# A change to a kernel

A Trainium2 kernel in raw Bass. Each change is traced through the code before it is run; then its result is given, and at the end why.

## The inputs

From the reference program:

~~~python
kernel_name = 'mk_early_fusion_d2_tok_img1024_r4_dbd7f9'
~~~

The reference program's inputs, by name, type and shape:

~~~text
x: float32 [16, 96, 96, 3]
txt: float32 [16, 77, 256]
L0_tok_W_proj: float32 [256, 768]
L0_tok_b_proj: float32 [256]
L0_tok_pos_emb: float32 [36, 256]
L0_attn_qkv_w: float32 [256, 768]
L0_attn_qkv_b: float32 [768]
L0_attn_out_w: float32 [256, 256]
L0_attn_out_b: float32 [256]
L0_ffn_up: float32 [8, 512, 256]
L0_ffn_gate: float32 [8, 512, 256]
L0_ffn_down: float32 [8, 256, 512]
L0_ffn_router: float32 [8, 256]
L0_ffn_w_up_s: float32 [512, 256]
L0_ffn_w_gate_s: float32 [512, 256]
L0_ffn_w_down_s: float32 [256, 512]
L1_attn_in_proj_w: float32 [512, 256]
L1_attn_in_proj_b: float32 [512]
L1_attn_conv_w: float32 [256, 1, 4]
L1_attn_conv_b: float32 [256]
L1_attn_x_proj_w: float32 [96, 256]
L1_attn_x_proj_b: float32 [96]
L1_attn_dt_proj_w: float32 [256, 64]
L1_attn_dt_proj_b: float32 [256]
L1_attn_A_log: float32 [1, 16]
L1_attn_D_param: float32 [256]
L1_attn_out_proj_w: float32 [256, 256]
L1_attn_out_proj_b: float32 [256]
L1_attn_skip_proj_w: float32 [256, 256]
L1_attn_skip_proj_b: float32 [256]
L1_ffn_clip_x: float32 [1]
L1_ffn_clip_down: float32 [1]
L1_ffn_w_gate: float32 [704, 256]
L1_ffn_w_up: float32 [704, 256]
L1_ffn_w_down: float32 [256, 704]
~~~

## The kernel

This version passes the check below. Parts that the changes do not touch are left out, as marked.

~~~python
from contextlib import ExitStack
import numpy as np
import concourse.bass as bass
from concourse import mybir
F32 = mybir.dt.float32
BF16 = mybir.dt.bfloat16
I32 = mybir.dt.int32
ALU = mybir.AluOpType
ACT = mybir.ActivationFunctionType
AX = mybir.AxisListType
P = 128
B, IMG, TXT, D = 16, 36, 77, 256
S = IMG + TXT
# ... lines 14 to 16 left out
KT = D // P
PATCH = 768
PK = PATCH // P
HEADS, HD = 16, 16
QUADS = HEADS // 4
# ... lines 22 to 38 left out
S4 = S + S % 2
# ... lines 40 to 53 left out
C_ID, C_MQ, C_MK, C_UP = 0, 128, 128 + S, 128 + 2 * S
C_REP = C_UP + S
# ... lines 56 to 61 left out
NCONST = C_RES8 + EXPERTS
class Seq:
    def __init__(self, eng, sem, base=0):
        self.eng, self.sem, self.base, self.n = eng, sem, base, 0
    def done(self, instruction):
        instruction.then_inc(self.sem, 1)
        self.n += 1
    def wait(self):
        self.eng.wait_ge(self.sem, self.base + self.n)
    def step(self, instruction):
        self.done(instruction)
        self.wait()
def build(nc, a, out):
    ctx = ExitStack()
    with ctx:
        def sb(name, shape, dt=F32):
            return ctx.enter_context(nc.sbuf_tensor(name, shape, dt))
        def sem(name):
            return ctx.enter_context(nc.semaphore(name))
        ps = ctx.enter_context(nc.psum_tensor("ps", [P, 8, 512], F32))
        resid = sb("resid", [S, B, D])
        const = sb("const", [P, NCONST])
# ... lines 84 to 96 left out
        ident = const[:, C_ID:C_ID + P]
# ... lines 98 to 111 left out
            def take(self, shape, parts=P):
                v = view(self.store, self.at, shape, parts)
                self.at += int(np.prod(shape))
                assert self.at <= self.store.shape[1], self.at
                return v
        pl = Place(arena)
# ... lines 118 to 122 left out
        pl = Place(work)
        qk_w = pl.take((KT, 2 * KT, P))
        qk_b = pl.take((2 * KT,))
        v_w = pl.take((KT, D))
        v_b = pl.take((D,), S)
# ... lines 128 to 143 stand in the diff
        attn_n = pl.take((D,), S)
        attn_nT = pl.take((KT, S))
        assert pl.at <= WORK - D
# ... lines 147 to 151 left out
        qz = view(xT2_flat, 0, (KT, 2, S))
        kz = view(xT2_flat, 2 * KT * S, (KT, 2, S))
        pl = Place(work)
# ... lines 155 to 177 left out
        xg = [pl.take((D,)) for _ in range(2)]
        xgT = [pl.take((KT, ETILE)) for _ in range(2)]
        e_gate = [pl.take((HID,)) for _ in range(2)]
        e_h = [pl.take((HID,)) for _ in range(2)]
        e_hT = pl.take((HT, ETILE))
        e_y = [pl.take((D,)) for _ in range(2)]
        w_int = [pl.take((D // 2,), 88).bitcast(BF16) for _ in range(2)]
        slots_in = nc.dram_tensor("slots_in", (SLOTS, D), F32).ap()
        slots_out = nc.dram_tensor("slots_out", (SLOTS, D), F32).ap()
        pl = Place(sh_w)
# ... lines 188 to 203 left out
        pl = Place(xT2_flat)
# ... lines 205 to 207 left out
        pl = Place(arena)
# ... lines 209 to 211 left out
        silu_res = [pl.take((KT, N)) for _ in range(2)]
        xc = [pl.take((KT, N)) for _ in range(2)]
# ... lines 214 to 218 left out
        bc3 = [pl.take((N // 2,), 96).bitcast(BF16) for _ in range(2)]
        sp_abs = pl.take((KT, N))
        sp_relu = pl.take((KT, N))
        delta = [pl.take((KT, N)) for _ in range(2)]
        dx = [pl.take((KT, N)) for _ in range(2)]
        drive = [pl.take((2, KT, N)) for _ in range(2)]
        state = [pl.take((2, KT, N)) for _ in range(2)]
        c_all = [pl.take((STATES, N)) for _ in range(2)]
        read = [pl.take((2, KT, N)) for _ in range(2)]
# ... lines 228 to 236 left out
        pl = Place(arena)
        hid = pl.take((FT, T), FP)
        f_gate = [pl.take((FG * S,), FP) for _ in range(4)]
        f_up = [pl.take((FG * S,), FP) for _ in range(2)]
# ... lines 241 to 250 left out
        answer_f = [pl.take((D,), S) for _ in range(2)]
        xqf = [pl.take((4, D), S) for _ in range(2)]
        xqb = [pl.take((4 * D // 2,), S).bitcast(BF16).rearrange("p (b d) -> p b d", b=4) for _ in range(2)]
# ... lines 254 to 257 left out
        cast_done, pool_set = sem("cast_done"), sem("pool_set")
        tok_ps, tokT_ready, tokback_ps, img_ready = sem("tok_ps"), sem("tokT_ready"), sem("tokback_ps"), sem("img_ready")
        stats_done, dve_ln, act_ln = sem("stats_done"), sem("dve_ln"), sem("act_ln")
        xn_ready, xnT_ps, xT_ready = sem("xn_ready"), sem("xnT_ps"), sem("xT_ready")
        qk_ps, qk_ready, v_ps, v_ready = sem("qk_ps"), sem("qk_ready"), sem("v_ps"), sem("v_ready")
        score_ps, negmax_ready, nmT_ps = sem("score_ps"), sem("negmax_ready"), sem("nmT_ps")
# ... lines 264 to 272 stand in the diff
        logits_ps, route, chosen_ready, counts_ps, slots_ready = (sem("logits_ps"), sem("route"), sem("chosen_ready"),
                                                                 sem("counts_ps"), sem("slots_ready"))
        sgate_ps, sup_ps, sgate_ready, sh_ready = sem("sgate_ps"), sem("sup_ps"), sem("sgate_ready"), sem("sh_ready")
# ... lines 276 to 280 left out
        ssm_in, aneg_done, diag_done, pick_done, pads_zero = (sem("ssm_in"), sem("aneg_done"), sem("diag_done"), sem("pick_done"),
# ... lines 282 to 294 left out
        f_step, xn4_ready, amax_ready, amaxT_ps, scale_ready, scale_ps = (sem("f_step"), sem("xn4_ready"), sem("amax_ready"),
# ... lines 296 to 307 left out
        def _(sp):
            for part in range(PK // 2):
                k = slice(2 * part, 2 * part + 2)
# ... lines 311 to 314 left out
            sp.dma_start(const[:, :], a["const"]).then_inc(const_in, 16)
            sp.dma_start(resid[IMG:S, :, :], a["txt"].rearrange("b s d -> s b d")).then_inc(txt_in, 16)
            for dst, name in ((qk_w, "qk_w"), (qk_b, "qk_b"), (v_w, "v_w"), (o_w, "o_w"), (head_mask, "head_mask")):
                sp.dma_start(dst, a[name]).then_inc(attn_in, 16)
            for dst, name in ((v_b, "v_b"), (o_b, "o_b")):
                sp.dma_start(dst[0:SROWS], a[name].broadcast_to([SROWS, D])).then_inc(attn_in, 16)
                sp.dma_start(dst[SROWS:S], a[name]).then_inc(attn_in, 16)
            for c, name in enumerate(("clip_x", "clip_h")):
                sp.dma_start(clips[:, c:c + 1], a[name].broadcast_to([P, 1])).then_inc(clip_in, 16)
            for dst, name in ((router_w[:, :, :], "router_w"), (sh_w[:, :], "sh_w")):
                sp.dma_start(dst, a[name]).then_inc(moe_in, 16)
            sp.wait_ge(pool_set, 1)
            sp.dma_start(slots_in.rearrange("(t p) d -> p t d", p=P),
                         zero.unsqueeze(1).broadcast_to([P, ETILES, D])).then_inc(slots_zeroed, 16)
# ... lines 329 to 332 left out
            def load_tile(j, par, first):
                if not first:
# ... lines 335 to 344 left out
            for dst, name in ((in_w, "in_w"), (in_b, "in_b"), (conv_w, "conv_w"), (conv_b, "conv_b"), (rank_w, "rank_w"),
                              (rank_b, "rank_b"), (bc_w, "bc_w"), (bc_b, "bc_b"), (dt_w, "dt_w"), (dt_b, "dt_b"),
                              (d_par, "d_par"), (out_w, "out_w"), (skip_w, "skip_w"), (outskip_b, "outskip_b")):
                sp.dma_start(dst, a[name]).then_inc(ssm_in, 16)
            sp.dma_start(raw_d, a["f_down"]).then_inc(ffn_d_in, 16)
            sp.dma_start(a_neg, a["a_log"].broadcast_to([P, STATES])).then_inc(ssm_in, 16)
            with sp.Fori(0, (ETILES - 2) // 2) as i:
# ... lines 352 to 357 left out
            for g in range(GROUPS):
# ... lines 359 to 364 left out
                sp.dma_start(c_all[par], c_rows[par].unsqueeze(0).broadcast_to([P, STATES, N])).then_inc(c_in[par], 16)
            for n in range(B // 2):
                sp.wait_ge(final_ready, 2 * n + 2)
                for rows in (slice(0, SROWS), slice(SROWS, S)):
                    sp.dma_start(out[2 * n:2 * n + 2, rows].rearrange("b s d -> s b d"), resid[rows, 2 * n:2 * n + 2, :]).then_inc(out_done, 16)
            sp.wait_ge(out_done, 16 * B)
        def pool_attention(pool):
            def spread_keys(b):
                pool.wait_ge(qk_ready, b + 1)
                pool.tensor_tensor(kz, qkT[:, KT:2 * KT, :].unsqueeze(2).broadcast_to([P, KT, 2, S]),
                                   head_mask.unsqueeze(1).unsqueeze(3).broadcast_to([P, KT, 2, S]), ALU.mult).then_inc(kz_ready, 1)
            def spread_queries(b):
                pool.tensor_tensor(qz, qkT[:, 0:KT, :].unsqueeze(2).broadcast_to([P, KT, 2, S]),
                                   head_mask.unsqueeze(1).unsqueeze(3).broadcast_to([P, KT, 2, S]), ALU.mult).then_inc(qz_ready, 1)
            def add_bias(b):
                pool.wait_ge(xn_ready, b + 1)
                pool.wait_ge(kz_ready, b + 1)
                pool.wait_ge(qz_ready, b + 1)
# ... lines 383 to 389 stand in the diff
                add_bias(b)
        def pool_ffn(pool):
            pool.sem_inc(hid_odd, 2)
            with pool.Fori(0, FG) as g:
# ... lines 394 to 400 left out
        def pool_ssm(pool):
            def split(g, par):
                pool.wait_ge(proj_ready, 4 * g + 4)
                mid, low = slice(32, 64), slice(64, 96)
                pool.tensor_tensor(bc_rest[low, :], bc[low, :], bc_hi[low, :], ALU.subtract).then_inc(bc_step, 1)
                pool.tensor_tensor(bc_mid[low, :], bc[low, :], bc_hi[low, :], ALU.subtract).then_inc(bc_step, 1)
                pool.tensor_tensor(bc3[par][mid, :], bc[mid, :], bc_hi[mid, :], ALU.subtract).then_inc(bc3_ready, 1)
                pool.wait_ge(bc_step, 2 * g + 2)
                pool.tensor_tensor(bc3[par][low, :], bc_rest[low, :], bc_mid[low, :], ALU.subtract).then_inc(bc3_ready, 1)
            def step(g, par, c_loads, more=True):
                for c in range(CHUNKS):
                    k = g * CHUNKS + c
                    kp = c % 2
                    if more and c == 5:
                        pool.wait_ge(pair_ready, k)
                        split(g + 1, 1 - par)
                        pool.wait_ge(bc3_ready, 2 * g + 4)
                    if c == 0:
                        pool.wait_ge(c_in[par], c_loads)
                    pool.wait_ge(state_ready, 2 * k + 4)
                    pool.wait_ge(read_used, k + 1)
                    pool.tensor_tensor(read[kp], state[kp], c_all[par][:, 2 * c:2 * c + 2, :].unsqueeze(2).broadcast_to([P, 2, KT, N]), ALU.mult)\
                        .then_inc(read_ready, 1)
                    pool.wait_ge(read_ready, k + 3)
                    pool.tensor_tensor(read[kp][:, 0], read[kp][:, 0], read[kp][:, 1], ALU.add).then_inc(pair_ready, 1)
# ... lines 426 to 428 left out
            split(0, 0)
            pool.wait_ge(bc3_ready, 2)
            step(0, 0, 16)
            with pool.Fori(0, (GROUPS - 2) // 2) as i:
                for half in range(2):
                    step(2 * i + 1 + half, 1 - half, 16 * i + 16 + 16 * half)
            step(GROUPS - 1, 1, 16 * (GROUPS // 2), more=False)
        @block.gpsimd
        def _(pool):
            pool.memset(zero, 0.0).then_inc(pool_set, 1)
            pool.memset(onesf[:, :], 1.0).then_inc(pool_set, 1)
            pool.memset(round_at[:, 0:1], ROUND).then_inc(pool_set, 1)
# ... lines 441 to 447 stand in the diff
            pool.wait_ge(xn2_ready, B)
            for b in range(B):
                pool.indirect_dma_start(slots_in, bass.IndirectOffsetOnAxis(ap=slot[:, b:b + 1], axis=0), xn2[:, b, :], None).then_inc(scattered, 16)
# ... lines 451 to 461 left out
        def act_rstd(act, turn, seqs=slice(0, B), load=True):
# ... lines 463 to 466 left out
            act.wait_ge(act_ln, 2 * turn + 1)
            act.activation(lnt[:, 3, seqs], lnt[:, 3, seqs], ACT.Exp, scale=-0.5).then_inc(act_ln, 1)
        def act_attention(act):
# ... lines 470 to 479 stand in the diff
                    act.activation(probs[:, r], ps[0:S, 3 + r, 0:4 * S].rearrange("p (j s) -> p j s", j=4),
                                   ACT.Exp, scale=1.0 / float(HD) ** 0.5).then_inc(probs_ready, 1)
            def outputs(b):
                act.wait_ge(av_ps, b + 1)
                act.activation(attn, ps[:, 7, 0:QUADS * S].rearrange("p (r s) -> p r s", r=QUADS), ACT.Copy).then_inc(attn_copied, 1)
            def turn_back(b):
# ... lines 486 to 504 stand in the diff
            for pair in range(B // 2):
                act.wait_ge(tokback_ps, pair + 1)
                act.activation(resid[0:IMG, 2 * pair:2 * pair + 2, :],
                               ps[0:IMG, 4 + pair % 4, :].rearrange("p (b d) -> p b d", b=2), ACT.Copy).then_inc(img_ready, 1)
        def act_router(act):
            for b in range(B):
# ... lines 511 to 513 left out
                act.activation(xT2[:, :, b * S:(b + 1) * S], ps[:, ROUTER_BANKS[b % 4], 0:KT * S].rearrange("p (k s) -> p k s", k=KT), ACT.Copy).then_inc(xT2_ready, 1)
        def act_shared(act):
            with act.Fori(0, (4 * HT) // 2) as i:
# ... lines 517 to 521 left out
        def act_experts(act):
            def turn(j, par):
                act.wait_ge(xgT_ps, j + 1)
                act.activation(xgT[par], ps[:, 0, 0:KT * ETILE].rearrange("p (k s) -> p k s", k=KT), ACT.Copy).then_inc(xgT_ready, 1)
# ... lines 526 to 528 left out
            def hidden(j):
                act.wait_ge(ehT_ps, j + 1)
                act.activation(e_hT, ps[:, 5, :].rearrange("p (m s) -> p m s", m=HT), ACT.Copy).then_inc(ehT_ready, 1)
            act.wait_ge(xgT_ps, 1)
            act.activation(xgT[0], ps[:, 0, 0:KT * ETILE].rearrange("p (k s) -> p k s", k=KT), ACT.Copy).then_inc(xgT_ready, 1)
            act.wait_ge(xgT_ps, 2)
            act.activation(xgT[1], ps[:, 0, 0:KT * ETILE].rearrange("p (k s) -> p k s", k=KT), ACT.Copy).then_inc(xgT_ready, 1)
            gate(0, 0)
            def step(j, par, weights):
                gate(j + 1, 1 - par)
                hidden(j)
                turn(j + 2, par)
                if weights:
                    act_weights(act, j - 4)
# ... lines 543 to 547 left out
            with act.Fori(2, 2 + FT) as i:
# ... lines 549 to 553 left out
        def act_weights(act, w):
            act.wait_ge(wqT_ps, w + 1)
            act.activation(guq[:, :, bass.ds(w * FP, FP)], psb(7)[:, 0:KT * FP].rearrange("p (k i) -> p k i", k=KT), ACT.Copy).then_inc(wqT_ready, 1)
        def act_weights_down(act):
            for n in range(4):
                act.wait_ge(wqT_ps, 2 * FT + n + 1)
                act.activation(dq[:, 2 * n:2 * n + 2, :], ps[0:FP, 1 + n, :].rearrange("p (m d) -> p m d", m=2), ACT.Copy).then_inc(wqT_ready, 1)
        def act_ffn(act):
# ... lines 562 to 567 left out
            def turn_x(g):
                for k in range(KT):
                    act.wait_ge(xqT_ps, KT * g + k + 1)
                    act.activation(xqT[:, k, g * 4 * S:(g + 1) * 4 * S].rearrange("p (b s) -> p b s", b=4),
                                   psb(2 * (g % 2) + k)[:, 0:4 * S4].rearrange("p (b s) -> p b s", b=4)[:, :, 0:S], ACT.Copy).then_inc(xqT_ready, 1)
# ... lines 573 to 580 left out
            with act.Fori(0, FG // 2) as turn:
                for m2 in range(2 * FT):
# ... lines 583 to 588 left out
                    if m % 2 == 1:
                        act.wait_ge(fup_ps, g * FT + m + 1)
                        act.activation(f_up[m // 2 % 2], ps[0:FP, 2 * pair + 1, 0:4 * S], ACT.Copy, scale=uscale[:, m:m + 1]).then_inc(fup_ready, 1)
# ... lines 592 to 603 left out
        def act_ssm(act):
            def turn(g, par):
                act.wait_ge(x3T_ps, g + 1)
                act.activation(x3T[par], ps[:, 0, 0:KT * N].rearrange("p (k s) -> p k s", k=KT), ACT.Copy).then_inc(x3T_ready, 1)
# ... lines 608 to 624 left out
            def projections(g, par, first=False):
# ... lines 626 to 629 left out
                for dst, rows in ((bc, 96), (bc_hi, 96), (bc3[par], 32)):
                    act.activation(dst[0:rows, :], ps[0:rows, 0, N:2 * N], ACT.Identity, bias=bc_b[0:rows, :]).then_inc(proj_ready, 1)
# ... lines 632 to 650 left out
            def step(g, par, more=True, before=True, turn_next=True):
                for c in range(CHUNKS):
                    if c < CHUNKS - 1:
                        decays(g, c + 1, par)
                    elif more:
                        decays(g + 1, 0, 1 - par)
                    if not before and c == OPENING:
                        pad(1)
                    if more:
                        if c == AT_SILU:
                            silus(g + 1, 1 - par)
                        if c == AT_RANK_OUT:
                            projections(g + 1, 1 - par)
                        if c == AT_SOFTPLUS:
                            softplus(g + 1)
                    elif c == 3:
                        act_rstd(act, 5, EARLY_SEQS, load=False)
                    if turn_next:
                        if c == AT_TURN:
                            turn(g + 2, par)
                        if c == AT_PAD:
                            pad(g + 2)
# ... lines 673 to 690 left out
        def _(act):
# ... lines 692 to 704 left out
        def dve_layernorm(dve, turn, seqs=slice(0, B)):
            q = Seq(dve, dve_ln, LN_OPS * turn)
            me, qe, mo, qo = (stats[:, seqs, k] for k in (1, 2, 4, 5))
            q.done(dve.tensor_tensor(lnt[:, 0, seqs], me, mo, ALU.add))
            q.done(dve.tensor_tensor(lnt[:, 1, seqs], me, mo, ALU.subtract))
# ... lines 710 to 723 left out
        def dve_tokens(dve):
            dve.wait_ge(const_in, 16)
            dve.tensor_copy(identb[:, :], ident).then_inc(cast_done, 1)
            for m, c in ((mask_q, C_MQ), (mask_k, C_MK)):
                dve.tensor_copy(m[:, :], const[0:S, c:c + S]).then_inc(cast_done, 1)
            dve.tensor_copy(upperb[:, :], const[0:S, C_UP:C_UP + S]).then_inc(cast_done, 1)
# ... lines 730 to 734 left out
            for m in range(KT):
                for c in range(2):
                    dve.wait_ge(tok_ps, 2 * m + c + 1)
                    h = B // 2 * IMG
                    dve.tensor_tensor(tokT[:, m, c * h:(c + 1) * h].rearrange("p (b n) -> p b n", n=IMG),
                                      ps[:, 2 * m + c, 0:h].rearrange("p (b n) -> p b n", n=IMG),
                                      pos[:, m, :].unsqueeze(1).broadcast_to([P, B // 2, IMG]), ALU.add).then_inc(tokT_ready, 1)
# ... lines 742 to 746 left out
        def dve_attention(dve):
            def normalise(b, first=False):
                if not first:
                    dve.wait_ge(xnT_ps, b)
                dve.tensor_scalar(xn, resid[:, b, :], mean[:, bass.ds(b, 1)], rstd[:, bass.ds(b, 1)], ALU.subtract, ALU.mult).then_inc(xn_ready, 1)
            def queries_keys(b):
# ... lines 753 to 779 stand in the diff
                dve.reciprocal(rsum, heads[:, :, HD:HD + 1]).then_inc(rsum_ready, 1)
                dve.wait_ge(rsum_ready, b + 1)
                dve.tensor_tensor(attn_n.rearrange("p (h e) -> p h e", h=HEADS), heads[:, :, 0:HD],
                                  rsum.broadcast_to([S, HEADS, HD]), ALU.mult).then_inc(attn_ready, 1)
            def add_resid(b):
                dve.wait_ge(oproj_ps, b + 1)
                dve.wait_ge(bias_added, b + 1)
# ... lines 787 to 814 stand in the diff
                dve_xn2(dve, b)
            weigh(B - 1)
            for b in range(TAIL_SEQS, B - 1):
# ... lines 818 to 822 left out
        def dve_xn2(dve, b):
            dve.tensor_scalar(xn2[:, b, :], resid[:, b, :], mean[:, b:b + 1], rstd[:, b:b + 1], ALU.subtract, ALU.mult).then_inc(xn2_ready, 1)
        def dve_router(dve):
# ... lines 826 to 829 left out
            q = Seq(dve, route)
            q.step(dve.tensor_copy(logits, ps[0:S, 7, 0:B * EXPERTS].rearrange("p (b e) -> p b e", b=B)))
            q.step(dve.tensor_reduce(rtop, logits, AX.X, ALU.max))
            q.step(dve.tensor_tensor(rpick, logits, rtop.broadcast_to([S, B, EXPERTS]), ALU.is_equal))
            e8 = const[0:S, C_E8:C_E8 + EXPERTS].unsqueeze(1).broadcast_to([S, B, EXPERTS])
            q.step(dve.tensor_tensor(rpick, rpick, e8, ALU.mult))
            q.step(dve.tensor_reduce(rtop, rpick, AX.X, ALU.min))
            q.step(dve.tensor_tensor(chosen, rtop.broadcast_to([S, B, EXPERTS]), e8, ALU.is_equal))
            assert q.n == CHOICE_OPS
            dve.tensor_copy(chosenb[:, :, :], chosen).then_inc(chosen_ready, 1)
        def dve_slots(dve):
            q = Seq(dve, route, CHOICE_OPS)
# ... lines 842 to 844 left out
            q.step(dve.tensor_tensor_scan(summed.rearrange("p e b -> p (e b)"), const[0:S, C_RES:C_RES + EXPERTS * B],
                                          total.rearrange("p e b -> p (e b)"), 0.0, ALU.mult, ALU.add))
            q.step(dve.tensor_tensor(etiles, summed[:, :, B - 1:B].broadcast_to([S, EXPERTS, NK128]),
                                     const[0:S, C_K128:C_K128 + NK128].unsqueeze(1).broadcast_to([S, EXPERTS, NK128]), ALU.is_gt))
            q.step(dve.tensor_reduce(ecount, etiles, AX.X, ALU.add))
            q.step(dve.tensor_tensor_scan(esum, const[0:S, C_RES8:C_RES8 + EXPERTS], ecount, 0.0, ALU.mult, ALU.add))
            q.done(dve.tensor_tensor(ebase, esum, ecount, ALU.subtract))
            q.done(dve.tensor_tensor(summed, summed, total, ALU.subtract))
            q.step(dve.tensor_tensor(tile_ge, const[0:S, C_TILE:C_TILE + ETILES].unsqueeze(2).broadcast_to([S, ETILES, EXPERTS]),
                                     esum.unsqueeze(1).broadcast_to([S, ETILES, EXPERTS]), ALU.is_ge))
            q.step(dve.tensor_reduce(tile_e, tile_ge, AX.X, ALU.add))
            q.done(dve.tensor_scalar(tile_expert[:, :], tile_e[0:1, :], float(EXPERTS - 1), None, ALU.min))
            q.step(dve.scalar_tensor_tensor(out=summed, in0=ebase.unsqueeze(2).broadcast_to([S, EXPERTS, B]), scalar=float(ETILE),
# ... lines 858 to 862 left out
        def dve_shared(dve):
# ... lines 864 to 875 left out
            with dve.Fori(1, 4) as g:
                group(g)
        def dve_experts(dve):
# ... lines 879 to 893 left out
            def step(j, par, stored, weights):
                hidden(j + 1, 1 - par)
                dve.wait_ge(ey_out[par], stored)
                answer(j, par)
                if weights:
                    dve_weights(dve, j - 2, par)
            with dve.Fori(1, 1 + FT) as i:
# ... lines 901 to 905 left out
            dve.wait_ge(ey_out[0], 8 * (ETILES - 2))
            answer(ETILES - 2, 0)
            dve.wait_ge(ey_out[1], 8 * (ETILES - 2))
# ... lines 909 to 915 stand in the diff
            raw = raw_gu[:, bass.ds(w, 1), :].rearrange("p o d -> p (o d)")
            scale = wscale[0:FP, :, :].rearrange("p n t -> p (n t)")[:, bass.ds(w, 1)]
            inverse = winv[0:FP, bass.ds(w, 1)]
            q = Seq(dve, wq_step, 4 * w)
# ... lines 920 to 924 left out
            dve.tensor_scalar(w_int[par], raw, ROUND, None, ALU.subtract).then_inc(wq_ready, 1)
        def dve_weights_down(dve):
            dve.wait_ge(ffn_d_in, 16)
            q = Seq(dve, wq_step, 4 * 2 * FT)
# ... lines 929 to 935 left out
            dve.tensor_scalar(raw_d, raw_d, ROUND, None, ALU.subtract).then_inc(wq_ready, 1)
        def dve_xn4(dve, b):
            dve.tensor_scalar(xn2[:, b, :], resid[:, b, :], mean[:, b:b + 1], rstd[:, b:b + 1],
                              ALU.subtract, ALU.mult).then_inc(xn4_ready, 1)
            dve.wait_ge(xn4_ready, b + 1)
            dve.tensor_reduce(lnt[:, 5, b:b + 1], xn2[:, b, :], AX.X, ALU.max, apply_absolute_value=True).then_inc(xmax_ready, 1)
        def dve_ffn(dve):
            dve.wait_ge(stats_done, 4 * B)
            dve_layernorm(dve, 6, LAST_SEQS)
# ... lines 945 to 951 stand in the diff
                q.step(dve.tensor_reduce(amax1[:, 0:1], ps[0:1, 7, 0:parts], AX.X, ALU.max))
                q.step(dve.tensor_scalar(amax1[:, 1:2], amax1[:, 0:1], clip_sig[0:1, turn:turn + 1], None, ALU.mult))
                dve.reciprocal(amax1[:, 2:3], amax1[:, 1:2]).then_inc(scale_ready, 1)
                dve.wait_ge(scale_ps, turn + 1)
                q.step(dve.tensor_copy(dst, ps[:, 7, 0:2]))
# ... lines 957 to 962 left out
            for g in range(FG):
# ... lines 964 to 968 left out
                dve.tensor_scalar(xqb[g % 2], xqf[g % 2], ROUND, None, ALU.subtract).then_inc(xq_ready, 1)
# ... lines 970 to 989 left out
            with dve.Fori(0, FG - 1) as g:
# ... lines 991 to 996 left out
            for k in range(KT):
                dve.tensor_scalar(diag_d[:, k, :], ident, dcol[:, k:k + 1], None, ALU.mult).then_inc(dscale_ready, 1)
# ... lines 999 to 1006 left out
            for piece in range(B // 2):
# ... lines 1008 to 1010 left out
                if piece % 2 == 0:
                    dve.wait_ge(hclip, piece + 1)
                    dve.tensor_scalar(hq[:, :, 2 * piece * S:(2 * piece + 2) * S], h, ROUND, None, ALU.subtract).then_inc(hq_even, 1)
# ... lines 1014 to 1017 left out
        def dve_ssm_tables(dve):
# ... lines 1019 to 1021 left out
            for m in range(KT):
                for t in range(TAPS):
                    dve.tensor_scalar(conv_diag[:, m, t, :], ident, conv_w[:, m, t:t + 1], None, ALU.mult).then_inc(diag_done, 1)
                dve.tensor_scalar(d_diag[:, m, :], ident, d_par[:, m:m + 1], None, ALU.mult).then_inc(diag_done, 1)
            dve.tensor_copy(pick, const[0:96, C_REP:C_REP + 32].unsqueeze(2).broadcast_to([96, 32, P])).then_inc(pick_done, 1)
        def dve_ssm(dve):
# ... lines 1028 to 1040 left out
            def normalise(g):
                for r in range(GB):
                    b = GB * g + r
                    dve.tensor_scalar(xn3[r], resid[:, b, :], mean[:, bass.ds(b, 1)], rstd[:, bass.ds(b, 1)],
                                      ALU.subtract, ALU.mult).then_inc(xn3_ready, 1)
# ... lines 1046 to 1076 left out
            def step(g, par, more=True, before=True, turn_next=True):
                for c in range(CHUNKS):
                    if turn_next and c == AT_NORMALISE:
                        normalise(g + 2)
                    chunk(g, c, par)
                    if before and c == AT_GATE:
                        gate(g - 1, 1 - par)
                    if before and c == AT_RESID:
                        add_resid(g - 1)
                    if more and c == AT_STEPS:
                        steps(g + 1, 1 - par)
                    if not more:
                        if c == 3:
                            dve.wait_ge(stats_done, 3 * B + EARLY_SEQS.stop)
                            dve_layernorm(dve, 5, EARLY_SEQS)
                        if c >= 4:
                            for b in range(4 * (c - 4), min(4 * (c - 4) + 4, EARLY_SEQS.stop)):
                                dve_xn4(dve, b)
# ... lines 1095 to 1111 left out
            step(GROUPS - 1, 1, more=False, turn_next=False)
# ... lines 1113 to 1115 left out
        def _(dve):
# ... lines 1117 to 1125 left out
        def pe_tokens(pe):
# ... lines 1127 to 1138 left out
            for pair in range(B // 2):
# ... lines 1140 to 1142 left out
                for r in range(2):
                    for m in range(KT):
                        b = 2 * pair + r
                        last = pe.transpose(ps[0:IMG, bank, r * D + m * P:r * D + (m + 1) * P], tokT[:, m, b * IMG:(b + 1) * IMG], ident)
                last.then_inc(tokback_ps, 1)
        def pe_attention(pe):
            def turn_x(b, after_v=True):
                pe.wait_ge(xn_ready, b + 1)
                if after_v:
                    pe.wait_ge(v_ready, b)
                for k in range(KT):
                    last = pe.transpose(ps[:, 0, k * S:(k + 1) * S], xn[:, k * P:(k + 1) * P], ident[0:S, 0:S])
                last.then_inc(xnT_ps, 1)
            def queries_keys(b):
                pe.wait_ge(xT_ready, b + 1)
                for t in range(2 * KT):
                    for k in range(KT):
                        last = pe.matmul(ps[:, 1, t * S:(t + 1) * S], qk_w[:, k, t, :], xT[:, k, :],
                                         start=k == 0, stop=k == KT - 1, skip_group_check=True)
                last.then_inc(qk_ps, 1)
            def values(b):
                for k in range(KT):
                    last = pe.matmul(ps[0:S, 0, 0:D], xT[:, k, :], v_w[:, k, :], start=k == 0, stop=k == KT - 1, skip_group_check=True)
                last.then_inc(v_ps, 1)
            def scores(b):
                pe.wait_ge(kz_ready, b + 1)
                for t in range(KT):
                    for r in range(QUADS):
                        rows = slice(32 * r, 32 * r + 32)
                        pe.matmul(ps[0:S, 3 + r, 2 * t * S:2 * (t + 1) * S], qkT[rows, t, :], kz[rows, t, :, :],
                                  start=t == 0, stop=False, tile_position=(32 * r, 0), skip_group_check=True)
                for r in range(QUADS):
# ... lines 1175 to 1209 stand in the diff
                pe.wait_ge(attn_copied, b + 1)
                if not first:
                    pe.wait_ge(resid1_ready, b)
                for r in range(QUADS):
                    last = pe.transpose(ps[0:S, 2, r * P:(r + 1) * P], attn[:, r, :], ident)
                last.then_inc(attnT_ps, 1)
            def turn_back(b):
                pe.wait_ge(attn_ready, b + 1)
                for k in range(KT):
                    last = pe.transpose(ps[:, 2, k * S:(k + 1) * S], attn_n[:, k * P:(k + 1) * P], ident[0:S, 0:S])
                last.then_inc(attn_nT_ps, 1)
            def project(b):
                pe.wait_ge(attn_nT_ready, b + 1)
# ... lines 1223 to 1259 stand in the diff
            turn_back(B - 1)
            pe.wait_ge(moe_in, 32)
            for b in range(TAIL_SEQS):
                pe_score(pe, b)
            project(B - 1)
        def pe_score(pe, b):
            pe.wait_ge(xT2_ready, b + 1)
            for k in range(KT):
                last = pe.matmul(ps[0:S, 7, b * EXPERTS:(b + 1) * EXPERTS], xT2[:, k, b * S:(b + 1) * S], router_w[:, k, :],
                                 start=k == 0, stop=k == KT - 1, skip_group_check=True)
            last.then_inc(logits_ps, 1)
        def pe_turn2(pe, b):
# ... lines 1272 to 1274 left out
            for k in range(KT):
                last = pe.transpose(ps[:, ROUTER_BANKS[b % 4], k * S:(k + 1) * S], xn2[:, b, k * P:(k + 1) * P], ident[0:S, 0:S])
# ... lines 1277 to 1290 left out
        def pe_shared(pe):
            pe.wait_ge(xT2_ready, B)
            def group(g):
# ... lines 1294 to 1302 left out
                for pair in range(2):
                    pe.wait_ge(sresid_ready, 2 * g + pair + 1)
                    for r in range(2):
                        for m in range(HT):
                            b = 2 * pair + r
                            last = pe.matmul(ps[0:S, pair, r * D:(r + 1) * D], s_hT[:, m, b * S:(b + 1) * S],
                                             sh_w[:, DOWN + m * D:DOWN + (m + 1) * D], start=m == 0, stop=m == HT - 1,
                                             skip_group_check=True)
# ... lines 1311 to 1315 left out
        def pe_experts(pe):
            def turn(j, par, half):
                pe.wait_ge(xg_in[par], half)
# ... lines 1319 to 1354 left out
            def step(j, par, loaded, weights):
                e_down = gate_up(j + 1, 1 - par, j)
                turn(j + 2, par, loaded)
                down(j, e_down)
                if weights:
                    pe_weights(pe, j - 4, par)
# ... lines 1361 to 1384 left out
        def pe_ffn(pe):
            def scales(turn, parts):
                pe.wait_ge(amax_ready, turn + 1)
                pe.transpose(ps[0:1, 7, 0:parts], amax[0:parts, :], ident[0:parts, 0:parts]).then_inc(amaxT_ps, 1)
# ... lines 1389 to 1421 left out
        def pe_ssm(pe):
# ... lines 1423 to 1447 left out
            def project_x(g, par):
                pe.wait_ge(xc_ready, KT * g + KT)
                pe.wait_ge(res_ready, KT * g + KT)
                for w, rows, at in ((rank_w, RANK, 0), (bc_w, 96, N)):
                    for k in range(KT):
                        last = pe.matmul(ps[0:rows, 0, at:at + N], w[:, k, :], xc[par][:, k, :], start=k == 0, stop=k == KT - 1,
                                         skip_group_check=True)
# ... lines 1455 to 1469 left out
            def reduce(g, c, par):
# ... lines 1471 to 1474 left out
                pe.matmul(ps[:, 6, 0:KT * N], ident, read[kp][:, 0].rearrange("p k s -> p (k s)"), start=c == 0,
                          stop=False, skip_group_check=True).then_inc(read_used, 1)
                if c == CHUNKS - 1:
                    for m in range(KT):
                        last = pe.matmul(ps[:, 6, m * N:(m + 1) * N], d_diag[:, m, :], xc[par][:, m, :], start=False, stop=True,
                                         skip_group_check=True)
# ... lines 1481 to 1494 left out
            def step(g, par, more=True, before=True, turn_next=True):
                for c in range(CHUNKS):
                    if c < CHUNKS - 1:
                        spread(g, c + 1, par)
                    elif more:
                        spread(g + 1, 0, 1 - par)
                    if not before and c <= OPENING:
                        project_in(1, 1, c)
                    if c == 0 and before:
                        reduce(g - 1, CHUNKS - 1, 1 - par)
                    if more:
                        if c == (AT_CONV if before else OPENING):
                            convolve(g + 1)
                        if c == AT_DT:
                            project_dt(g + 1)
                    if turn_next:
                        if c == AT_TURN:
                            turn(g + 2)
                        if c >= AT_IN:
                            project_in(g + 2, par, c - AT_IN)
                    if c > 0:
                        reduce(g, c - 1, par)
                    if before and c == AT_OUT:
                        project_out(g - 1)
                    if more and c == AT_RANK:
                        project_x(g + 1, 1 - par)
                    if c == AT_SKIP:
                        if before:
                            pe.wait_ge(resid3_ready, g)
                        skip(g, par)
            pe.wait_ge(diag_done, KT * (TAPS + 1))
            pe.wait_ge(pick_done, 2)
# ... lines 1527 to 1545 left out
        def _(pe):
# ... lines 1547 to 1554 left out
def _constants():
# ... lines 1556 to 1561 left out
    c[:, C_REP:C_REP + 32] = np.tile(np.eye(32), (4, 1))
# ... lines 1563 to 1620 left out
~~~

## The check

Each version is built for the chip and then run in the instruction-level simulator with its race detector on. The run must end, and the outputs must be finite and agree with the reference within bounds. A version can fail by a data race, a semaphore race, a deadlock, NaN or inf, wrong values, a read of memory that it has not written, or a refusal by the build. The simulator fills memory that was never written with NaN and refuses most reads of bytes that still belong to an earlier tile.

## Change 1, to the kernel above

~~~diff
--- before.py
+++ after.py
@@ -128,16 +128,13 @@
         o_w = pl.take((KT, D))
         o_b = pl.take((D,), S)
         head_mask = pl.take((2,))
-        max_pick = pl.take((HEADS * P // 2,), 96).bitcast(BF16).rearrange("p (h m) -> p h m", h=HEADS)
+        max_pick = pl.take((4, S))
         xn = pl.take((D,), S)
         xT = pl.take((KT, S))
         qkT = pl.take((2 * KT, S))
-        negmax = pl.take((3, 32), S)
-        nm_rest = pl.take((S,), 96)
-        nm_hi = pl.take((S4 // 2,), 96).bitcast(BF16)[:, 0:S]
-        nm_mid = pl.take((S4 // 2,), 96).bitcast(BF16)[:, 0:S]
-        nm3 = pl.take((S4 // 2,), 96).bitcast(BF16)[:, 0:S]
-        vh = pl.take((HEADS, 32), S)
+        negmax = pl.take((QUADS, 32), S)
+        nmT = pl.take((S,))
+        vh = [pl.take((HEADS, 32), S) for _ in range(2)]
         probs = pl.take((QUADS, 4, S), S)
         attn = pl.take((QUADS, S))
         rsum = pl.take((HEADS, 1), S)
@@ -264,9 +261,8 @@
         scoreT_ps, probs_ready, av_ps = sem("scoreT_ps"), sem("probs_ready"), sem("av_ps")
         attn_copied, attnT_ps, rsum_ready, attn_ready = sem("attn_copied"), sem("attnT_ps"), sem("rsum_ready"), sem("attn_ready")
         attn_nT_ps, attn_nT_ready = sem("attn_nT_ps"), sem("attn_nT_ready")
-        oproj_ps, resid1_ready, bias_added, negmax3_ready = sem("oproj_ps"), sem("resid1_ready"), sem("bias_added"), sem("negmax3_ready")
-        kz_ready, qz_ready, nm_hi_ready, nm3_ready = (sem("kz_ready"), sem("qz_ready"), sem("nm_hi_ready"),
-                                                                         sem("nm3_ready"))
+        oproj_ps, resid1_ready, bias_added = sem("oproj_ps"), sem("resid1_ready"), sem("bias_added")
+        kz_ready, qz_ready, nm_copied = sem("kz_ready"), sem("qz_ready"), sem("nm_copied")
         out_done = sem("out_done")
         moe_in, experts_in, slots_zeroed = sem("moe_in"), sem("experts_in"), sem("slots_zeroed")
         xn2_ready, xn2T_ps, xT2_ready = sem("xn2_ready"), sem("xn2T_ps"), sem("xT2_ready")
@@ -383,7 +379,7 @@
                 pool.tensor_tensor(resid[:, b, :], resid[:, b, :], o_b, ALU.add).then_inc(bias_added, 1)
                 pool.wait_ge(bias_added, b + 1)
             pool.wait_ge(attn_in, ATTN_LOADS * 16)
-            pool.wait_ge(pool_set, 7)
+            pool.wait_ge(pool_set, 8)
             with pool.Fori(0, B) as b:
                 spread_keys(b)
                 spread_queries(b)
@@ -441,7 +437,8 @@
             pool.memset(round_at[:, 1:2], -ROUND).then_inc(pool_set, 1)
             pool.memset(ones2[:, :], 1.0).then_inc(pool_set, 1)
             pool.memset(negmax, 0.0).then_inc(pool_set, 1)
-            pool.memset(vh, 1.0).then_inc(pool_set, 1)
+            for half in vh:
+                pool.memset(half, 1.0).then_inc(pool_set, 1)
             pool_attention(pool)
             pool.wait_ge(slots_zeroed, 16)
             pool.wait_ge(slots_ready, 1)
@@ -470,10 +467,9 @@
             def turn_x(b):
                 act.wait_ge(xnT_ps, b + 1)
                 act.activation(xT, ps[:, 0, 0:KT * S].rearrange("p (k s) -> p k s", k=KT), ACT.Copy).then_inc(xT_ready, 1)
-            def high_parts(b):
+            def maxima_turned(b):
                 act.wait_ge(nmT_ps, b + 1)
-                for dst, rows in ((nm_hi, 96), (nm3, 32)):
-                    act.activation(dst[0:rows, :], ps[0:rows, 7, 0:S], ACT.Copy).then_inc(nm_hi_ready, 1)
+                act.activation(nmT, ps[:, 7, 0:S], ACT.Copy).then_inc(nm_copied, 1)
             def exps(b):
                 for r in range(QUADS):
                     act.wait_ge(scoreT_ps, QUADS * b + r + 1)
@@ -486,19 +482,21 @@
                 act.wait_ge(attn_nT_ps, b + 1)
                 act.activation(attn_nT, ps[:, 2, 0:KT * S].rearrange("p (k s) -> p k s", k=KT), ACT.Copy).then_inc(attn_nT_ready, 1)
             def step(b, back=True, more=True):
+                if back:
+                    outputs(b - 1)
                 if more:
                     turn_x(b + 1)
-                high_parts(b)
+                maxima_turned(b)
                 if back:
                     turn_back(b - 1)
                 exps(b)
-                outputs(b)
             act.wait_ge(attn_in, ATTN_LOADS * 16)
             turn_x(0)
             step(0, back=False)
             with act.Fori(0, B - 2) as i:
                 step(i + 1)
             step(B - 1, more=False)
+            outputs(B - 1)
             act_rstd(act, 1, BUT_ONE_SEQS)
             turn_back(B - 1)
         def act_tokens(act):
@@ -753,27 +751,15 @@
                 dve.wait_ge(qk_ps, b + 1)
                 dve.tensor_tensor(qkT, ps[:, 1, 0:2 * KT * S].rearrange("p (t s) -> p t s", t=2 * KT),
                                   qk_b.unsqueeze(2).broadcast_to([P, 2 * KT, S]), ALU.add).then_inc(qk_ready, 1)
-            def values(b, first=False):
+            def values(b, par):
                 dve.wait_ge(v_ps, b + 1)
-                if not first:
-                    dve.wait_ge(av_ps, b)
-                dve.tensor_tensor(vh[:, :, 0:HD], ps[0:S, 0, 0:D].rearrange("p (h e) -> p h e", h=HEADS),
+                dve.tensor_tensor(vh[par][:, :, 0:HD], ps[0:S, 0, 0:D].rearrange("p (h e) -> p h e", h=HEADS),
                                   v_b.rearrange("p (h e) -> p h e", h=HEADS), ALU.add).then_inc(v_ready, 1)
             def maxima(b):
                 for r in range(QUADS):
                     dve.wait_ge(score_ps, QUADS * b + r + 1)
-                    dve.tensor_reduce(negmax[:, 0, 4 * r:4 * r + 4].unsqueeze(2), ps[0:S, 3 + r, 0:4 * S].rearrange("p (j s) -> p j s", j=4),
+                    dve.tensor_reduce(negmax[:, r, 0:4].unsqueeze(2), ps[0:S, 3 + r, 0:4 * S].rearrange("p (j s) -> p j s", j=4),
                                       AX.X, ALU.max, negate=True).then_inc(negmax_ready, 1)
-                dve.wait_ge(negmax_ready, QUADS * b + QUADS)
-                dve.tensor_copy(negmax[:, 1:3, 0:HEADS], negmax[:, 0, 0:HEADS].unsqueeze(1).broadcast_to([S, 2, HEADS])).then_inc(negmax3_ready, 1)
-            def split(b):
-                mid, low = slice(32, 64), slice(64, 96)
-                q = Seq(dve, f_step, 2 * b)
-                dve.wait_ge(nm_hi_ready, 2 * b + 2)
-                q.step(dve.tensor_tensor(nm_rest, ps[0:96, 7, 0:S], nm_hi, ALU.subtract))
-                dve.tensor_copy(nm3[mid, :], nm_rest[mid, :]).then_inc(nm3_ready, 1)
-                q.step(dve.tensor_copy(nm_mid[low, :], nm_rest[low, :]))
-                dve.tensor_tensor(nm3[low, :], nm_rest[low, :], nm_mid[low, :], ALU.subtract).then_inc(nm3_ready, 1)
             def weigh(b):
                 dve.wait_ge(attnT_ps, b + 1)
                 heads = ps[0:S, 2, :].rearrange("p (h e) -> p h e", h=HEADS)
@@ -787,28 +773,27 @@
                 dve.tensor_tensor(resid[:, b, :], ps[0:S, 2, 0:D], resid[:, b, :], ALU.add).then_inc(resid1_ready, 1)
                 dve.wait_ge(resid1_ready, b + 1)
                 dve.bn_stats(stats[:, b, :], resid[:, b, :]).then_inc(stats_done, 1)
-            def step(b, first=False, last=False):
+            def step(b, par, first=False, last=False):
                 if not last:
                     normalise(b + 1)
                 maxima(b)
                 if not first:
                     weigh(b - 1)
-                split(b)
                 if not last:
                     queries_keys(b + 1)
+                    values(b + 1, 1 - par)
                 if not first:
                     add_resid(b - 1)
-                if not last:
-                    values(b + 1)
             dve.wait_ge(attn_in, ATTN_LOADS * 16)
             normalise(0, first=True)
-            dve.tensor_copy(max_pick, const[0:96, C_REP:C_REP + HEADS].unsqueeze(2).broadcast_to([96, HEADS, P])).then_inc(pick_done, 1)
+            dve.tensor_copy(max_pick, const[:, C_REP:C_REP + 4].unsqueeze(2).broadcast_to([P, 4, S])).then_inc(pick_done, 1)
             queries_keys(0)
-            values(0, first=True)
-            step(0, first=True)
-            with dve.Fori(0, B - 2) as i:
-                step(i + 1)
-            step(B - 1, last=True)
+            values(0, 0)
+            step(0, 0, first=True)
+            with dve.Fori(0, (B - 2) // 2) as i:
+                for half in range(2):
+                    step(2 * i + 1 + half, 1 - half)
+            step(B - 1, 1, last=True)
             dve.wait_ge(stats_done, B + B - 1)
             dve_layernorm(dve, 1, BUT_ONE_SEQS)
             for b in range(TAIL_SEQS):
@@ -909,7 +894,7 @@
             answer(ETILES - 1, 1)
         def dve_clips(dve):
             dve.wait_ge(clip_exp, 1)
-            q = Seq(dve, f_step, 2 * B)
+            q = Seq(dve, f_step)
             q.step(dve.tensor_scalar(clip_sig[:, :], clip_sig[:, :], 1.0, QMAX, ALU.add, ALU.mult))
             q.step(dve.reciprocal(clip_sig[:, :], clip_sig[:, :]))
         def dve_weights(dve, w, par):
@@ -945,7 +930,7 @@
             for b in range(LAST_SEQS.start, B):
                 dve_xn4(dve, b)
             dve.wait_ge(xmax_ready, B)
-            q = Seq(dve, f_step, 2 * B + 2)
+            q = Seq(dve, f_step, 2)
             def scales(turn, source, parts, dst):
                 dve.tensor_reduce(amax[0:parts, :], source, AX.X, ALU.max, apply_absolute_value=True).then_inc(amax_ready, 1)
                 dve.wait_ge(amaxT_ps, turn + 1)
@@ -1175,35 +1160,37 @@
                     mask(r, mask_q, stop=True).then_inc(score_ps, 1)
             def scores_t(b):
                 pe.wait_ge(qz_ready, b + 1)
-                for half in range(2):
-                    pe.wait_ge(negmax_ready, 4 * b + 2 * half + 2)
-                    for t in range(KT):
-                        for r in range(2 * half, 2 * half + 2):
-                            rows = slice(32 * r, 32 * r + 32)
-                            pe.matmul(ps[0:S, 3 + r, 2 * t * S:2 * (t + 1) * S], qkT[rows, KT + t, :], qz[rows, t, :, :],
-                                      start=t == 0, stop=False, tile_position=(32 * r, 0), skip_group_check=True)
+                for t in range(KT):
+                    for r in range(QUADS):
+                        rows = slice(32 * r, 32 * r + 32)
+                        pe.matmul(ps[0:S, 3 + r, 2 * t * S:2 * (t + 1) * S], qkT[rows, KT + t, :], qz[rows, t, :, :],
+                                  start=t == 0, stop=False, tile_position=(32 * r, 0), skip_group_check=True)
                 for r in range(QUADS):
                     mask(r, mask_k, stop=False)
             def mask(r, m, stop):
                 return pe.matmul(ps[0:S, 3 + r, 0:4 * S], identb[0:S, 0:S], m[:, :].unsqueeze(1).broadcast_to([S, 4, S]),
                                  start=False, stop=stop, skip_group_check=True)
-            def turn_max(b):
-                pe.wait_ge(negmax3_ready, b + 1)
-                pe.transpose(ps[0:96, 7, 0:S], negmax.rearrange("p n h -> p (n h)"), ident[0:S, 0:S]).then_inc(nmT_ps, 1)
+            def turn_max(b, first=False):
+                pe.wait_ge(negmax_ready, QUADS * b + QUADS)
+                if not first:
+                    pe.wait_ge(attn_copied, b)
+                pe.transpose(ps[:, 7, 0:S], negmax.rearrange("p n h -> p (n h)"), ident[0:S, 0:S]).then_inc(nmT_ps, 1)
             def less_max(b):
-                pe.wait_ge(nm_hi_ready, 2 * b + 2)
-                pe.wait_ge(nm3_ready, 2 * b + 2)
-                for r in range(QUADS):
-                    for j in range(4):
-                        last = pe.matmul(ps[0:S, 3 + r, j * S:(j + 1) * S], max_pick[:, 4 * r + j, 0:S], nm3, start=False, stop=True, skip_group_check=True)
-                    last.then_inc(scoreT_ps, 1)
-            def weighted(b):
+                pe.wait_ge(nm_copied, b + 1)
+                for j in range(4):
+                    for r in range(QUADS):
+                        rows = slice(32 * r, 32 * r + 32)
+                        last = pe.matmul(ps[0:S, 3 + r, j * S:(j + 1) * S], max_pick[rows, j, :], nmT[rows, :], start=False, stop=True,
+                                         tile_position=(32 * r, 0), skip_group_check=True)
+                        if j == 3:
+                            last.then_inc(scoreT_ps, 1)
+            def weighted(b, par):
                 pe.wait_ge(v_ready, b + 1)
                 for r in range(QUADS):
                     pe.wait_ge(probs_ready, QUADS * b + r + 1)
                     for j in range(4):
                         c = slice(32 * j, 32 * j + 32)
-                        last = pe.matmul(ps[c, 7, r * S:(r + 1) * S], vh[:, 4 * r + j, :], probs[:, r, j, :],
+                        last = pe.matmul(ps[c, 7, r * S:(r + 1) * S], vh[par][:, 4 * r + j, :], probs[:, r, j, :],
                                          start=True, stop=True, tile_position=(0, 32 * j), skip_group_check=True)
                 last.then_inc(av_ps, 1)
             def turn_heads(b, first=False):
@@ -1223,37 +1210,41 @@
                 for k in range(KT):
                     last = pe.matmul(ps[0:S, 2, 0:D], attn_nT[:, k, :], o_w[:, k, :], start=k == 0, stop=k == KT - 1)
                 last.then_inc(oproj_ps, 1)
-            def step(b, back=True, more=True, first_back=False):
+            def step(b, par, back=True, more=True, first_back=False):
                 scores(b)
                 if back:
-                    turn_heads(b - 1, first_back)
+                    weighted(b - 1, 1 - par)
                 if more:
                     turn_x(b + 1)
+                turn_max(b, first=not back)
                 scores_t(b)
-                turn_max(b)
                 if back:
-                    turn_back(b - 1)
+                    turn_heads(b - 1, first_back)
                 if more:
                     queries_keys(b + 1)
                 less_max(b)
                 if back:
-                    project(b - 1)
+                    turn_back(b - 1)
                 if more:
                     values(b + 1)
-                weighted(b)
+                if back:
+                    project(b - 1)
             pe.wait_ge(attn_in, ATTN_LOADS * 16)
             pe.wait_ge(cast_done, 5)
-            pe.wait_ge(pool_set, 7)
+            pe.wait_ge(pool_set, 8)
             pe.wait_ge(img_ready, B // 2)
             turn_x(0, after_v=False)
             queries_keys(0)
             values(0)
             pe.wait_ge(pick_done, 1)
-            step(0, back=False)
-            step(1, first_back=True)
-            with pe.Fori(0, B - 3) as i:
-                step(i + 2)
-            step(B - 1, more=False)
+            step(0, 0, back=False)
+            step(1, 1, first_back=True)
+            with pe.Fori(0, (B - 4) // 2) as i:
+                for half in range(2):
+                    step(2 * i + 2 + half, half)
+            step(B - 2, 0)
+            step(B - 1, 1, more=False)
+            weighted(B - 1, 1)
             turn_heads(B - 1)
             for b in range(TAIL_SEQS):
                 pe_turn2(pe, b)
~~~

### Trace

1. The diff, in order.
- Layout: `max_pick` becomes (4, S) fp32 on 128 partitions; `negmax` becomes (QUADS, 32); the three-part split buffers go; `nmT` is new; `vh` becomes a pair.
- Semaphores: `negmax3_ready`, `nm_hi_ready` and `nm3_ready` go; `nm_copied` is new.
- Pool: one more memset, and `pool_set` is awaited at 8.
- ACT: `high_parts` becomes `maxima_turned` (bank 7 to `nmT`); `outputs(b - 1)` moves to the head of step b.
- DVE: `values(b, par)` loses its `av_ps` wait; `maxima` writes `negmax[:, r, 0:4]`; `split` goes; the loop is unrolled by two.
- `f_step`: bases 2B and 2B+2 become 0 and 2.
- PE: `scores_t` loses its `negmax_ready` waits; `turn_max` gains waits; `less_max` uses row tiles; `weighted(b-1)` moves from the end of step b-1 to after `scores(b)`.

2. Space, in fp32 words per partition. Removed: 1024 (`max_pick`), 96 (`negmax`), 113 + 3·57 = 284 (split buffers), 512 (`vh`), which is 1916. Added: 452, 128, 113 and 1024, which is 1717. The region shrinks by 199 words, so `assert pl.at <= WORK - D` is not endangered.

3. `pool_set`: the memsets are zero, onesf, two round_at, ones2, negmax and two vh halves, 8 in all. Is each half set before DVE writes it? DVE `values` waits `v_ps`, which PE raises only after `pe.wait_ge(pool_set, 8)`. `maxima` waits `score_ps`, behind the same wait. Both close.

4. `f_step`: the removed `split` made two steps per sequence, 2B in total. `dve_clips` makes two `q.step` calls from 0, and `dve_ffn` starts at 2. The counts agree.

5. `less_max` arithmetic: C_REP holds four stacked 32×32 identities, so `max_pick[32r+i, j, :]` is 1 exactly where i = j, for j in 0..3. The transpose puts `negmax[:, r, j]` at row 32r+j of `nmT`. Row tile r therefore adds the negated maximum `negmax[:, r, j]` to columns j·S to (j+1)·S of bank 3+r. The zero columns 4..31 come from the memset. Each row tile has its own bank, and the Trainium skill's PSUM page says that different row tiles are not able to access the same PSUM bank at the same time. The operands are fp32 SBUF slices starting at 0, 32, 64 and 96. The values close.

6. Bank 7. At b = 1, `weighted(0, 0)` writes it after `less_max(0)` waited `nm_copied` ≥ 1, so ACT's read for `nmT` is over. `turn_max(1)` waits `attn_copied` ≥ 1, after `outputs(0)`. At b = 15 it waits 15, after `outputs(14)`. The final `weighted(15, 1)` follows `less_max(15)`, which waited `nm_copied` ≥ 16. Bank 7 is ordered.

7. `vh` halves. DVE step 1 writes `vh[0]` for sequence 2, having waited `v_ps` ≥ 3. PE raises that in `values(2)`, after `weighted(0, 0)` in the same step, and matmuls complete in program order by the skill's TensorE page. The parities agree: PE's loop covers b = 2..13 with par = b % 2, and DVE's covers 1..14 with `1 - half`. The dropped `av_ps` wait is replaced by this route.

8. `scores_t(b)` overwrites banks 3..6 that DVE `maxima(b)` reads. It now has no `negmax_ready` wait of its own, but `turn_max(b)` stands before it on PE and waits `negmax_ready` ≥ 4b+4. At b = 0 that is 4, all four reductions. This read is protected.

9. Does anything order the next overwrite of banks 3..6, `scores(b)`, after ACT's `exps(b-1)`? `exps` reads `ps[0:S, 3 + r, 0:4 * S]` and increments `probs_ready`. Formerly `weighted(b-1)` closed step b-1, and its `pe.wait_ge(probs_ready, QUADS * b + r + 1)` stood before `scores(b)`. Now step b begins with `scores(b)`, and `weighted(b - 1, 1 - par)` follows it. The visible body of `scores` has one wait: `pe.wait_ge(kz_ready, b + 1)`.

10. Follow that wait for b = 1. `kz_ready` ≥ 2 comes from Pool `spread_keys(1)`, after `add_bias(0)`, which waits only `xn_ready`, `kz_ready` and `qz_ready` of sequence 0. `spread_keys(1)` waits `qk_ready` ≥ 2, from DVE `queries_keys(1)`, which waits `qk_ps` ≥ 2. PE raises that in `queries_keys(1)` of step 0, before `less_max(0)`. `exps(0)` can start only after `less_max(0)` raises `scoreT_ps`. So the chain feeding `kz_ready` can finish before any exponential starts.

11. Other waits on PE between `less_max(0)` and `scores(1)`: step 0 has only `values(1)`, which has no wait. In a middle trip, say b = 5, `turn_back(3)` waits `attn_ready` and `project(3)` waits `attn_nT_ready` ≥ 4 before `scores(5)`. ACT produces the latter in its `turn_back(3)`, placed before `exps(4)` in ACT step 4. DVE's `weigh(3)` depends on heads of sequence 3. Neither reaches `probs_ready` of sequence 4. At b = 15, `project(13)` likewise stops short of `exps(14)`. No transitive edge exists on any trip.

12. Consequence: after `less_max(0)`, PE runs two 256-column matmuls of `values(1)` and, with `kz` ready, writes bank 3 with `start=t == 0`, then banks 4, 5 and 6. ACT is meanwhile making four activations of 452 elements each, reading the same banks and partitions 0..112. The skill's PSUM page says a TensorE write with a ScalarE read in one bank and quadrant is a collision that hardware does not arbitrate. It is also an overwrite of unread shifted scores.

13. Remaining places. `probs`: `exps(b)` waits `scoreT_ps` from `less_max(b)`, after `weighted(b-1)`. `attn`: `outputs(b-1)` waits `av_ps`, raised after `turn_heads(b-2)`. `nmT`: its rewrite waits `nmT_ps`, raised after the previous `less_max`. These are ordered. For a cycle: ACT's leading `outputs(b-1)` needs `weighted(b-1)`, which needs `exps(b-1)` from ACT's previous step and `scores(b)`, which needs only Pool and DVE of the previous step. `turn_x(b+1)` needs `v_ready` ≥ b+1, from DVE step b-1. No wait is circular.

14. Weighing: layout, counts and arithmetic hold and no deadlock appears. The unordered pair is `scores(b)` writing against `exps(b-1)` reading banks 3..6, first met at b = 1 and present on every later trip. Wrong values could follow from it, but the race detector should meet the access first. The forecast is a data race in PSUM.

Verdict before the run: it fails with a data race (chance of passing: 4 in 100).

### Result

The version failed with a data race.

~~~text
PsumBankConflict: PSUM bank conflict (core 0): PE WRITE(ps) and the earlier Activation READ(ps) both use PSUM bank 3, partitions 0-31, and nothing orders them: the earlier instruction is Activation instruction #15 and engine PE is only synchronized with Activation instructions through #14.
Prior Instruction I-844 : ACT Activation wait:S[scoreT_ps]>=1 out=[dt.float32@work_set+5217:[[9472, 113], [1, 452]]] in=[dt.float32@ps_set+1536:[[4096, 113], [1, 452]], 0, 0.25, 0] func=ActivationFunctionType.Exp  update:S[probs_ready]++1
Current Instruction I-3791 :  PE Matmult wait:S[kz_ready]>=2 out=[dt.float32@ps_set+1536:[[4096, 113], [1, 226]]] in=[dt.float32@xT2_set+452:[[3616, 32], [1, 226]], dt.float32@work_set+3500:[[9472, 32], [1, 113]]] start_tensor_calc=True stop_tensor_calc=False tile_size=(32, 128) tile_position=(0, 0) 
~~~

## Trying a fix

Steps 9 to 12 found this fault: the PE write waiting `kz_ready` >= 2 is `scores(1)` on bank 3, and Activation #15, waiting `scoreT_ps` >= 1, is the first activation of `exps(0)`. A repair must order each bank's first write after its exponential; a per-bank `probs_ready` wait keeps `weighted` late.

~~~diff
--- before.py
+++ after.py
@@ -1150,8 +1150,10 @@
                     last = pe.matmul(ps[0:S, 0, 0:D], xT[:, k, :], v_w[:, k, :], start=k == 0, stop=k == KT - 1, skip_group_check=True)
                 last.then_inc(v_ps, 1)
-            def scores(b):
+            def scores(b, first=False):
                 pe.wait_ge(kz_ready, b + 1)
                 for t in range(KT):
                     for r in range(QUADS):
+                        if t == 0 and not first:
+                            pe.wait_ge(probs_ready, QUADS * (b - 1) + r + 1)
                         rows = slice(32 * r, 32 * r + 32)
                         pe.matmul(ps[0:S, 3 + r, 2 * t * S:2 * (t + 1) * S], qkT[rows, t, :], kz[rows, t, :, :],
@@ -1212,5 +1214,5 @@
                 last.then_inc(oproj_ps, 1)
             def step(b, par, back=True, more=True, first_back=False):
-                scores(b)
+                scores(b, first=not back)
                 if back:
                     weighted(b - 1, 1 - par)
~~~

Before the first write to bank 3+r, PE now has the count 4(b-1)+r+1, which ACT raises when that bank's exponential ends. Sequence 0 has no earlier exponential and skips the wait. `exps(b-1)` needs `less_max(b-1)`, `turn_back(b-2)` and other PE work, all issued in step b-1, so no cycle arises. Bank 7, `vh`, `probs` and `qkT` remain ordered by other waits. The remaining risk is a hidden fault in left-out lines or buffer reuse. Chance of passing: 88 in 100.

The patched version passed the check.

The run confirms that the race on banks 3 to 6 is gone and that no second fault lay behind it; the patched version was not run on a chip. The patch cures the fault: each bank's first write waits until the exponential of that bank has ended, and `weighted` stays late. It gives up starting `scores(b)` ahead of those reads, an overlap that was never safe.

## Why change 1 failed

A write into a PSUM bank must be ordered after another engine's last read of what the bank held in the same quadrant. Before the change, the `probs_ready` waits inside `weighted` closed step b-1 and so also kept the next `scores` off banks 3 to 6; that protection moved with the block.

A chip is exposed as well: an overwrite that lands before the read, even without overlap, would still destroy unread scores.

The trace in hindsight. The forecast was right, by the right cause. Steps 9 to 11 decided it: the one wait in `scores` is `kz_ready`, and its chain ends before `exps`.

Step 13 is false in "`scores(b)`, which needs only Pool and DVE of the previous step": `kz_ready` >= b + 1 needs `qk_ready` >= b + 1, hence `qk_ps` from PE and `xT_ready` from ACT's `turn_x(b)`; those are earlier work, so no cycle follows. Step 10's "waits only" leaves out `pool.wait_ge(bias_added, b + 1)` in `add_bias`; that is Pool's own increment, so the chain still ends before `exps`.

The patched version, which keeps the rest of change 1, settles the doubts on bank 7, the `vh` halves, `f_step` and deadlock for the simulator.

To carry over. When a block is moved later on an engine's queue, list the waits inside it and check which later accesses relied on them; here a `probs_ready` wait for operands also guarded the PSUM banks that the next `scores` overwrites.
